# A change to a kernel

A Trainium2 kernel in raw Bass. Each change is traced through the code before it is run; then its result is given, and at the end why.

## The inputs

From the reference program:

~~~python
kernel_name = 'mk_adj_resnorm_d1_adj_r2_5a28fe'
_drawn_inputs = setup_inputs
def setup_inputs(seed: int=0):
    np.random.seed(seed)
    _w = jnp.asarray
    def _rec_inputs():
        import jax
        import jax.numpy as jnp
        _gk = jax.random.key(seed)
        x = 7.22e-05 + 1 * jax.random.normal(jax.random.fold_in(_gk, 1), (128, 128, 512), jnp.float32)
        _a = jax.random.bernoulli(jax.random.fold_in(_gk, 2), 0.125, (128, 128, 128))
        _a = jnp.logical_or(_a, jnp.swapaxes(_a, -1, -2))
        _a = jnp.logical_or(_a, jnp.eye(128, dtype=bool))
        _af = _a.astype(jnp.float32)
        _af = _af * jax.random.uniform(jax.random.fold_in(_gk, 3), (128, 128, 128), jnp.float32, 0.05, 4.42607)
        adj = _af
        return (x, adj)
    x, adj = _rec_inputs()
    def _L0_gnn_setup():
        import jax, jax.numpy as jnp
        import numpy as np
        NUM_HEADS = 16
        key = jax.random.key(seed)
        ks = jax.random.split(key, 7)
        B, N, D = (16, 256, 512)
        return {'x': jax.random.normal(ks[0], (B, N, D), dtype=jnp.float32), 'spatial_encoding': jax.random.normal(ks[1], (B, N, N), dtype=jnp.float32), 'edge_encoding': jax.random.normal(ks[2], (B, N, N), dtype=jnp.float32), 'Wq': jax.random.normal(ks[3], (D, D), dtype=jnp.float32) * D ** (-0.5), 'Wk': jax.random.normal(ks[4], (D, D), dtype=jnp.float32) * D ** (-0.5), 'Wv': jax.random.normal(ks[5], (D, D), dtype=jnp.float32) * D ** (-0.5), 'Wo': jax.random.normal(ks[6], (D, D), dtype=jnp.float32) * D ** (-0.5)}
    _L0_gnn_all = _L0_gnn_setup()
    _L0_gnn_in = {k: v for k, v in _L0_gnn_all.items() if k in ('Wq', 'Wk', 'Wv', 'Wo')}
    del _L0_gnn_all
    return {'x': x, 'adj': adj, 'L0_gnn_Wq': _L0_gnn_in['Wq'], 'L0_gnn_Wk': _L0_gnn_in['Wk'], 'L0_gnn_Wv': _L0_gnn_in['Wv'], 'L0_gnn_Wo': _L0_gnn_in['Wo']}
def setup_inputs(seed=0):
    import zlib
    import numpy as np
    out = dict(_drawn_inputs(seed))
    spreads = {}
    factors = {}
    for name, (base, spread) in spreads.items():
        noise = np.random.default_rng([zlib.crc32(name.encode()), seed]).standard_normal(out[name].shape)
        drawn = base * np.exp(spread * noise) if base else spread * noise
        out[name] = jnp.asarray(drawn.astype(out[name].dtype))
    for name, factor in factors.items():
        out[name] = (out[name] * factor).astype(out[name].dtype)
    return out
~~~

## The kernel

This version passes the check below. Parts that the changes do not touch are left out, as marked.

~~~python
from contextlib import ExitStack
import concourse.bass as bass
from concourse import mybir
F32 = mybir.dt.float32
F32R = mybir.dt.float32r
U8 = mybir.dt.uint8
I32 = mybir.dt.int32
ALU = mybir.AluOpType
ACT = mybir.ActivationFunctionType
AX = mybir.AxisListType
P = 128
GRAPHS = 128
NODES = 128
D = 512
HEADS = 16
HD = D // HEADS
CH = D // P
TILES = CH
TH = HEADS // TILES
GG = 4
GROUPS = GRAPHS // GG
PHASES = GROUPS * TILES
PAIR = 2
BANKS = 3
BLOCK = 32
BLOCKS = NODES // BLOCK
SCALE = float(D) ** -0.5
EPS = 1e-5
BIG = 3.0e38
INF = float("inf")
ORDER = "kqvo"
WEIGHT = {"q": 0, "k": 1, "v": 2, "o": 3}
PLAN = [[("k", 1, 0), ("q", 1, 0), ("v", 3, 0), ("o", 3, -2)],
# ... lines 34 to 36 left out
FIRST_PLAN = [[("q", 1, 0), ("v", 0, 0), ("v", 1, 0), ("v", 2, 0)],
# ... lines 38 to 40 left out
LAST_PLAN = [PLAN[0],
# ... lines 42 to 44 left out
BEFORE = [("k", 0, 0), ("q", 0, 0), ("k", 1, 0)]
O_LAG = GG + 1
LAST = PHASES - 1
AFTER = [("o", 0, -1), ("o", 1, -1), ("o", 2, -1), ("o", 3, -1)]
def slots(f):
    g, t = f // TILES, f % TILES
    if f < 0:
        plan, g = BEFORE, 0
    elif f == PHASES:
        plan = AFTER
    elif g == GROUPS - 1:
        plan = LAST_PLAN[t]
    else:
        plan = PLAN[t] if g else FIRST_PLAN[t]
    return [(kind, g + ahead, index) for kind, index, ahead in plan if g + ahead >= 0]
def count(kind, g, index):
    return GG * g + index + 1
def bank_uses():
    uses = [use for f in range(-1, PHASES) for use in slots(f)]
    return uses + [use for use in slots(PHASES) if use[2] != 1]
USES = bank_uses()
USE = {use: u for u, use in enumerate(USES)}
def o_slot(g, tile):
    return tile + TILES * (g % PAIR)
def window_chunk(f):
    g, t = f // TILES, f % TILES
    chunk = {3: (g + 2, 1), 0: (g + 1, 2), 1: (g + 1, 3)}.get(t)
    return chunk if chunk and 2 <= chunk[0] < GROUPS else None
def late_chunk(f):
    g, t = f // TILES, f % TILES
    return (g + 2, 0) if t == 2 and g + 2 < GROUPS else None
def loaded_chunk(f):
    g, t = f // TILES, f % TILES
    chunk = {1: (g + 2, 0), 2: (g + 2, 1), 3: (g + 2, 2), 0: (g + 1, 3)}[t]
    return chunk if 2 <= chunk[0] < GROUPS else None
def build(nc, xt_d, x_d, adj_d, wq_d, wk_d, wv_d, wo_d, out_d, blocks_d):
    ctx = ExitStack()
    with ctx:
        def sb(name, shape, dt=F32):
            return ctx.enter_context(nc.sbuf_tensor(name, shape, dt))
        def bank(name):
            return ctx.enter_context(nc.psum_tensor(name, [P, 512], F32))
        def sem(name):
            return ctx.enter_context(nc.semaphore(name))
# ... lines 89 to 98 left out
        neg_a = sb("neg_a", [P, GG, TH, NODES])
        e_sb = sb("e_sb", [P, GG, TH, NODES])
        e_b = sb("e_b", [P, GG * TH * NODES])
        e_t = sb("e_t", [P, GG * TH * NODES])
        o_hi = sb("o_hi", [P, PAIR * TILES, 512], F32R)
        o_lo = sb("o_lo", [P, PAIR * TILES, 512], F32R)
        ident = sb("ident", [P, P])
        constants = sb("constants", [P, 5])
        ones, eps, minus_half, one_and_half, minus_one = (constants[:, c:c + 1] for c in range(5))
        neg_max = sb("neg_max", [P, GG, TH])
        is_zero = sb("is_zero", [P, 2 * TH * NODES // 4], I32)
        folded_once = sb("folded_once", [P, 2 * TH, 16], I32)
        folded_twice = sb("folded_twice", [P, 2 * TH, 8], I32)
        folded = sb("folded", [P, 2, 2 * TH, 4], I32)
        all_zero = sb("all_zero", [P, 2, 2 * TH])
        sums = sb("sums", [P, GG, TH])
        recip = sb("recip", [P, GG, TH])
        nonzero = sb("nonzero", [P, GG, TH])
# ... lines 117 to 133 left out
        ps_o = bank("ps_o")
        consts = sem("consts")
        CONSTS = 11
# ... lines 137 to 142 left out
        x_loaded = [sem(f"x_loaded{i}") for i in range(GG)]
# ... lines 144 to 149 left out
        made = {kind: sem(f"{kind}_made") for kind in "qkvo"}
        v_copied = sem("v_copied")
        q_copied = sem("q_copied")
        k_copied = sem("k_copied")
        scores_done = sem("scores_done")
        biased = sem("biased")
        zero_step = sem("zero_step")
        folded_done = sem("folded_done")
        min_done = sem("min_done")
        exp_done = sem("exp_done")
        transposed = sem("transposed")
        saved = [sem(f"saved{half}") for half in range(2)]
        moved = sem("moved")
# ... lines 163 to 165 left out
        nonzero_done = sem("nonzero_done")
        recip_done = sem("recip_done")
        r_done = sem("r_done")
        normalised = sem("normalised")
        o_hi_done = sem("o_hi_done")
        o_lo_done = sem("o_lo_done")
        added = sem("added")
        stats_done = sem("stats_done")
# ... lines 174 to 181 left out
        xt_stage |= {(1, c): e_t[:, 512 * c:512 * (c + 1)] for c in range(CH)}
        def x_row(g, i):
            return v_sb[:, 1 - g % PAIR, i, :] if g == GROUPS - 1 else x_sb[:, i, :]
        def product_bank(kind, g, index):
            return ps_s[0] if (kind, g, index) == ("o", GROUPS - 1, 1) else ps_w[USE[kind, g, index] % BANKS]
        def turned_bank(i):
            return ps_s[(1, 2, 3, 1)[i]]
        def last_values_bank(half):
            return ps_s[2] if half else ps_o
        block = ctx.enter_context(nc.Block())
        @block.sync
        def _(sp):
            def stage_w(kind, c):
                sp.dma_start(w_stage[kind][:, c], {"q": wq_d, "v": wv_d, "o": wo_d}[kind][:, c]
                             ).then_inc(w_loaded[kind, c], 16)
            def stage_chunk(g, c):
                sp.dma_start(xt_stage[g, c], xt_d[g, c]).then_inc(xt_staged[g, c], 16)
            def load_chunk(chunk):
                if chunk is None:
                    return
                g, c = chunk
                if g > 2 or c >= 2:
                    before = CH * g + c - 2
                    sp.wait_ge(xt_hi_done, before + 1)
                    sp.wait_ge(xt_lo_done, before + 1 - CH)
                sp.dma_start(xt_raw[:, c % 2, :], xt_d[g, c]).then_inc(xt_loaded[c % 2], 16)
            def store(n):
                g, i = n // GG, n % GG
                if n >= 0:
                    sp.wait_ge(normed, n + 1)
                    sp.dma_start(out_d[g, :, i, :], x_row(g, i)).then_inc(stored[i], 16)
            def load_x(n):
                g, i = n // GG, n % GG
                if n < 0 or g == GROUPS - 1:
                    return
                if n == 0:
                    sp.wait_ge(w_hi_done, 4 * CH)
                    sp.wait_ge(wo_lo_done, CH)
                if g:
                    sp.wait_ge(stored[i], 16 * g)
                sp.dma_start(x_sb[:, i, :], x_d[g, :, i, :]).then_inc(x_loaded[i], 16)
            def save_blocks(f, half):
                sp.wait_ge(transposed, 2 * f + half + 1)
                sp.dma_start(blocks_d[f % 2, :, :, half], blocks_half[:, half]
                             ).then_inc(saved[half], 16)
# ... lines 227 to 249 left out
            for f in range(PHASES):
                g, t = f // TILES, f % TILES
                if f:
                    save_blocks(f - 1, 1)
                store(f - O_LAG - 2)
                load_x(f - GG)
                load_chunk(loaded_chunk(f))
                if t == 0 and g + 1 < GROUPS:
                    if g:
                        sp.wait_ge(biased, GG * f)
                    sp.dma_start(adj_sb[:, (g + 1) % PAIR], adj_d[g + 1]).then_inc(adj_loaded[(g + 1) % PAIR], 16)
                if f:
                    move_blocks(f - 1)
                if f == LAST - 1:
                    sp.wait_ge(values_done, GG * (GROUPS - 1))
                    sp.dma_start(v_sb[:, 1 - (GROUPS - 1) % PAIR], x_d[GROUPS - 1]).then_inc(last_x_loaded, 16)
                if f < LAST:
                    save_blocks(f, 0)
            for n in range(LAST - O_LAG - 1, GRAPHS):
                store(n)
            for i in range(GG):
                sp.wait_ge(stored[i], 16 * GROUPS)
        @block.gpsimd
        def _(pool):
# ... lines 274 to 284 left out
            pool.wait_ge(consts, CONSTS)
            def rest(out, whole, hi):
                return pool.tensor_tensor(out, whole, hi.bitcast(F32), ALU.subtract)
            def zeros(f, half):
                n = 2 * f + half
                rows = neg_a[:, 2 * half:2 * half + 2].rearrange("p i h n -> p (i h n)")
                pool.wait_ge(biased, GG * f + 2 * half + 2)
                if n:
                    pool.wait_ge(folded_done, n)
                pool.tensor_scalar(is_zero[:, :].bitcast(U8), rows, 0.0, None, ALU.is_equal).then_inc(zero_step, 1)
                words = is_zero[:, :].rearrange("p (r c) -> p r c", r=2 * TH)
                pool.wait_ge(zero_step, 3 * n + 1)
                pool.tensor_tensor(folded_once[:, :, :], words[:, :, 0:16], words[:, :, 16:32], ALU.add).then_inc(zero_step, 1)
                pool.wait_ge(zero_step, 3 * n + 2)
                pool.tensor_tensor(folded_twice[:, :, :], folded_once[:, :, 0:8], folded_once[:, :, 8:16],
                                   ALU.add).then_inc(zero_step, 1)
                if f:
                    pool.wait_ge(min_done, n - 1)
                pool.wait_ge(zero_step, 3 * n + 3)
                pool.tensor_tensor(folded[:, half], folded_twice[:, :, 0:4], folded_twice[:, :, 4:8],
                                   ALU.add).then_inc(folded_done, 1)
            def chunk_lo(chunk):
                if chunk:
                    g, c = chunk
                    pool.wait_ge(xt_hi_done, CH * g + c + 1)
                    rest(xt_lo[:, g % PAIR, c, :], xt_raw[:, c % 2, :], xt_hi[:, g % PAIR, c, :]).then_inc(xt_lo_done, 1)
            def ln(f, s):
                todo = slots(f)
                if not -len(todo) <= s < len(todo) or todo[s][0] != "o":
                    return
                _, g, i = todo[s]
                n = count("o", g, i)
                ve, minus_mean, y, vy, vyy, half, left = (ln_tmp[:, c:c + 1] for c in range(7))
                def own(c):
                    pool.wait_ge(pool_step, 8 * (n - 1) + c)
                if n > 1:
                    pool.wait_ge(rstd_done, n - 1)
                pool.wait_ge(mean_done, n)
                pool.tensor_tensor(ve, mean_var[:, i, 1:2], eps, ALU.add).then_inc(pool_step, 1)
                pool.tensor_tensor(minus_mean, mean_var[:, i, 0:1], minus_one, ALU.mult).then_inc(pool_step, 1)
                own(1)
                pool.tensor_tensor(y, ve, minus_half, ALU.pow).then_inc(pool_step, 1)
                own(3)
                pool.tensor_tensor(vy, ve, y, ALU.mult).then_inc(pool_step, 1)
                own(4)
                pool.tensor_tensor(vyy, vy, y, ALU.mult).then_inc(pool_step, 1)
                own(5)
                pool.tensor_tensor(half, vyy, minus_half, ALU.mult).then_inc(pool_step, 1)
                own(6)
                pool.tensor_tensor(left, half, one_and_half, ALU.add).then_inc(pool_step, 1)
                own(7)
                pool.tensor_tensor(rstd[:, i:i + 1], y, left, ALU.mult).then_inc(pool_step, 1)
                own(8)
                pool.tensor_tensor(shift[:, i:i + 1], minus_mean, rstd[:, i:i + 1], ALU.mult).then_inc(rstd_done, 1)
            def ln_two(g, half, call):
# ... lines 340 to 346 left out
                def own(c):
                    pool.wait_ge(pool_step, 8 * call + c)
                pool.wait_ge(rstd_done, n)
                pool.wait_ge(mean_done, n + 2)
                pool.tensor_tensor(ve, moments[:, :, 1], eps, ALU.add).then_inc(pool_step, 1)
                pool.tensor_tensor(minus_mean, moments[:, :, 0], minus_one, ALU.mult).then_inc(pool_step, 1)
                own(1)
                pool.tensor_tensor(y, ve, minus_half, ALU.pow).then_inc(pool_step, 1)
                own(3)
                pool.tensor_tensor(vy, ve, y, ALU.mult).then_inc(pool_step, 1)
                own(4)
                pool.tensor_tensor(vyy, vy, y, ALU.mult).then_inc(pool_step, 1)
                own(5)
                pool.tensor_tensor(half_vyy, vyy, minus_half, ALU.mult).then_inc(pool_step, 1)
                own(6)
                pool.tensor_tensor(left, half_vyy, one_and_half, ALU.add).then_inc(pool_step, 1)
                own(7)
                pool.tensor_tensor(to_rstd[:, two], y, left, ALU.mult).then_inc(pool_step, 1)
                own(8)
                pool.tensor_tensor(to_shift[:, two], minus_mean, to_rstd[:, two], ALU.mult).then_inc(rstd_done, 2)
            for c in range(CH):
                pool.wait_ge(xt_hi_done, CH + c + 1)
                rest(xt_lo[:, 1, c, :], xt_stage[1, c], xt_hi[:, 1, c, :]).then_inc(xt_lo_done, 1)
            for c in range(CH):
                pool.wait_ge(w_hi_done, 3 * CH + c + 1)
                rest(w_lo[:, WEIGHT["o"], c, :], w_stage["o"][:, c], w_hi[:, WEIGHT["o"], c, :]).then_inc(wo_lo_done, 1)
            for f in range(PHASES):
                chunk_lo(window_chunk(f))
                zeros(f, 0)
                zeros(f, 1)
                if f:
                    ln(f - 1, -1)
                chunk_lo(late_chunk(f))
# ... lines 380 to 383 left out
        def _(pe):
            def split_product(out, chunks, lhs_hi, lhs_lo, rhs_hi, rhs_lo, before=None, early=None):
                if before and early:
                    for c in range(chunks):
# ... lines 388 to 401 left out
            def wait_bank(u):
                if u >= BANKS:
                    kind, g, index = USES[u - BANKS]
                    free = {"k": k_copied, "q": q_copied, "v": v_copied, "o": added}[kind]
                    pe.wait_ge(free, count(kind, g, index))
            def weight_product(kind, g, index, before=None, early=None):
                u = USE[kind, g, index]
                wait_bank(u)
                out = product_bank(kind, g, index)[:, :]
                par = g % PAIR
                w, cols = WEIGHT[kind], slice(index * P, (index + 1) * P)
                if kind in "qk":
                    last = split_product(out, CH, lambda c: w_hi[:, w, c, cols], lambda c: w_lo[:, w, c, cols],
                                         lambda c: xt_hi[:, par, c, :], lambda c: xt_lo[:, par, c, :], before, early)
                elif kind == "v":
                    last = split_product(out, CH, lambda c: xt_hi[:, par, c, cols], lambda c: xt_lo[:, par, c, cols],
                                         lambda c: w_hi[:, w, c, :], lambda c: w_lo[:, w, c, :], before)
                else:
                    last = split_product(out, CH, lambda c: o_hi[:, o_slot(g, c), cols],
                                         lambda c: o_lo[:, o_slot(g, c), cols],
                                         lambda c: w_hi[:, w, c, :], lambda c: w_lo[:, w, c, :], before)
                last.then_inc(made[kind], 1)
            def first_product(kind, index):
                def early(c):
                    pe.wait_ge(xt_hi_done, c + 1)
                    pe.wait_ge(w_hi_done, c + 1)
                def before(c):
                    if kind == "k":
                        pe.wait_ge(xt0_lo_done, c + 1)
                    n = CH * ORDER.index(kind) + c + 1
                    pe.wait_ge(w_hi_done, n)
                    pe.wait_ge(w_lo_done, n)
                weight_product(kind, 0, index, before if index == 0 else None, early if kind == "k" else None)
            def turn(i):
                pe.wait_ge(biased, GG * PHASES)
                if i == GG - 1:
                    pe.wait_ge(turned_copied, 1)
                pe.wait_ge(normalised, 2 * LAST + i // 2 + 1)
                for h in range(TH):
                    last = pe.transpose(turned_bank(i)[:, h * P:(h + 1) * P], e_sb[:, i, h, :], ident[:, :])
                last.then_inc(turned, 1)
            def scores(f):
                pe.wait_ge(k_copied, f + 1)
                pe.wait_ge(q_copied, f + 1)
                if f:
                    pe.wait_ge(biased, GG * f)
                slot = f % TILES % 2
                for i in range(GG):
# ... lines 450 to 455 left out
            def values(f, quads, out):
                g, t = f // TILES, f % TILES
                if t == 0:
                    pe.wait_ge(v_copied, GG * (g + 1))
                if f:
                    pe.wait_ge(o_lo_done, f)
                if f < LAST:
                    pe.wait_ge(moved, 16 * BLOCKS * (f + 1))
                for i in quads:
                    if f == LAST:
                        pe.wait_ge(turned_copied, i + 1)
                    for h in range(TH):
                        cols = slice((TH * t + h) * HD, (TH * t + h + 1) * HD)
                        weights = t_plain[:, i, h, :] if f == LAST else t_blocks[:, :, i // 2, i % 2, h, :]
                        last = pe.matmul(out[HD * h:HD * (h + 1), i * P:(i + 1) * P],
                                         v_sb[:, g % PAIR, i, cols], weights, start=True, stop=True)
                last.then_inc(values_done, 1)
            def output(g, index):
                if index == 0:
                    if g == 0:
                        pe.wait_ge(w_hi_done, 4 * CH)
                        pe.wait_ge(wo_lo_done, CH)
                    pe.wait_ge(o_lo_done, TILES * (g + 1))
                weight_product("o", g, index)
            def last_output(index, tiles):
                g = GROUPS - 1
                w, cols, out = WEIGHT["o"], slice(index * P, (index + 1) * P), product_bank("o", g, index)[:, :]
                for c in tiles:
                    hi, lo = o_hi[:, o_slot(g, c), cols], o_lo[:, o_slot(g, c), cols]
                    pe.matmul(out, lo, w_hi[:, w, c, :], start=(c == 0), stop=False)
                    pe.matmul(out, hi, w_lo[:, w, c, :], start=False, stop=False)
                    last = pe.matmul(out, hi, w_hi[:, w, c, :], start=False, stop=(c == TILES - 1))
                return last
# ... lines 489 to 512 left out
            older, third, late = range(TILES - 2), (TILES - 2,), (TILES - 1,)
            pe.wait_ge(o_lo_done, LAST - 1)
            wait_bank(USE["o", GROUPS - 1, 0])
            last_output(0, older)
            pe.wait_ge(biased, GG * PHASES)
            last_output(1, older)
            wait_bank(USE["o", GROUPS - 1, 2])
# ... lines 520 to 522 left out
            turn(1)
            wait_bank(USE["o", GROUPS - 1, 3])
            last_output(3, older)
            pe.wait_ge(o_lo_done, LAST)
            last_output(0, third)
            last_output(1, third)
            values(LAST, (0, 1), last_values_bank(0))
            turn(2)
            turn(3)
            last_output(2, third)
            last_output(3, third)
            pe.wait_ge(o_lo_done, PHASES)
            last_output(0, late).then_inc(made["o"], 1)
            last_output(1, late).then_inc(made["o"], 1)
            values(LAST, (2, 3), last_values_bank(1))
            pe.wait_ge(o_lo_done, PHASES + 1)
            last_output(2, late).then_inc(made["o"], 1)
            last_output(3, late).then_inc(made["o"], 1)
        @block.scalar
        def _(act):
            def copy(out, in_, scale=1.0):
                return act.activation(out, in_, ACT.Copy, scale=scale)
            def take(f, s):
                todo = slots(f)
                if not -len(todo) <= s < len(todo) or todo[s][0] == "o":
                    return
                kind, g, index = todo[s]
                in_ = ps_w[USE[kind, g, index] % BANKS][:, :]
                act.wait_ge(made[kind], count(kind, g, index))
                if kind == "v":
                    copy(v_sb[:, g % PAIR, index, :], in_).then_inc(v_copied, 1)
                elif kind == "q":
                    copy(q_sb[:, index % 2, :], in_, SCALE).then_inc(q_copied, 1)
                else:
                    copy(k_sb[:, index % 2, :], in_).then_inc(k_copied, 1)
            def weight_hi(kind):
                for c in range(CH):
                    act.wait_ge(w_loaded[kind, c], 16)
                    copy(w_hi[:, WEIGHT[kind], c, :], w_stage[kind][:, c]).then_inc(w_hi_done, 1)
            def staged_hi(g, c):
                act.wait_ge(xt_staged[g, c], 16)
                copy(xt_hi[:, g, c, :], xt_stage[g, c]).then_inc(xt_hi_done, 1)
            def chunk_hi(chunk):
                if chunk:
                    g, c = chunk
                    if c == 0:
                        act.wait_ge(made["q"], TILES * (g - 1))
                    act.wait_ge(xt_loaded[c % 2], 16 * (2 * (g - 2) + c // 2 + 1))
                    copy(xt_hi[:, g % PAIR, c, :], xt_raw[:, c % 2, :]).then_inc(xt_hi_done, 1)
            def normalise(f, s):
                todo = slots(f)
                if -len(todo) <= s < len(todo) and todo[s][0] == "o":
                    _, g, i = todo[s]
                    n = count("o", g, i)
                    if f == LAST:
                        n = GG * (GROUPS - 1)
                    act.wait_ge(rstd_done, n)
                    row = x_row(g, i)
                    act.activation(row, row, ACT.Identity, scale=rstd[:, i:i + 1],
                                   bias=shift[:, i:i + 1]).then_inc(normed, 1)
            def normalise_last(i):
                act.wait_ge(rstd_done, GG * (GROUPS - 1) + 2 * (i // 2) + 2)
                row = x_row(GROUPS - 1, i)
                act.activation(row, row, ACT.Identity, scale=last_rstd[:, i:i + 1],
                               bias=last_shift[:, i:i + 1]).then_inc(normed, 1)
            def exps(f, i):
                if f and i % 2 == 0:
                    act.wait_ge(transposed, 2 * (f - 1) + i // 2 + 1)
                act.wait_ge(biased, count("t", f, i))
                for h in range(TH):
                    last = act.activation(e_sb[:, i, h, :], neg_a[:, i, h, :], ACT.Exp, scale=-1.0,
                                          bias=neg_max[:, i, h:h + 1], accum_out=sums[:, i, h:h + 1])
                last.then_inc(exp_done, 1)
            def turned_out(i):
                act.wait_ge(values_done, LAST)
                act.wait_ge(turned, i + 1)
                copy(t_plain[:, i].rearrange("p a b -> p (a b)"), turned_bank(i)[:, :]).then_inc(turned_copied, 1)
            def values_hi(f):
                g, t = f // TILES, f % TILES
                if g > 1:
                    act.wait_ge(made["o"], GG * (g - 1))
                act.wait_ge(values_done, f + 1)
                copy(o_hi[:, o_slot(g, t), :], ps_o[:, :]).then_inc(o_hi_done, 1)
            def values_hi_half(half):
                cols = slice(2 * P * half, 2 * P * (half + 1))
                bank = last_values_bank(half)
                act.wait_ge(made["o"], GG * (GROUPS - 2))
                act.wait_ge(values_done, PHASES + half)
                copy(o_hi[:, o_slot(GROUPS - 1, TILES - 1), cols], bank[:, cols]).then_inc(o_hi_done, 1)
            for c in range(CH):
                act.dma_start(w_stage["k"][:, c], wk_d[:, c]).then_inc(w_loaded["k", c], 16)
            for c in range(CH):
                staged_hi(0, c)
                act.wait_ge(w_loaded["k", c], 16)
                copy(w_hi[:, WEIGHT["k"], c, :], w_stage["k"][:, c]).then_inc(w_hi_done, 1)
            weight_hi("q")
            take(-1, 0)
# ... lines 620 to 622 left out
                staged_hi(1, c)
            take(-1, 2)
            for f in range(PHASES):
                if f > 1:
                    values_hi(f - 2)
                chunk_hi(window_chunk(f))
                if f == 0:
                    act.wait_ge(w_lo_done, 2 * CH)
                for i in range(GG):
                    exps(f, i)
                    if i % 2:
                        take(f, i // 2)
                if f == 0:
                    weight_hi("o")
                else:
                    normalise(f - 1, -1)
                chunk_hi(late_chunk(f))
                for s in range(2, len(slots(f))):
                    take(f, s)
            values_hi(LAST - 1)
            turned_out(0)
            turned_out(1)
# ... lines 645 to 653 left out
        def _(dve):
            def rest(out, whole, hi):
                return dve.tensor_tensor(out, whole, hi.bitcast(F32), ALU.subtract)
            def weight_lo(kind, c):
                dve.wait_ge(w_hi_done, CH * ORDER.index(kind) + c + 1)
                w = WEIGHT[kind]
                rest(w_lo[:, w, c, :], w_stage[kind][:, c], w_hi[:, w, c, :]).then_inc(w_lo_done, 1)
            def double_adj(g):
                dve.wait_ge(adj_loaded[g % PAIR], 16 * (g // PAIR + 1))
                adj = adj_sb[:, g % PAIR].rearrange("p a b -> p (a b)")
                dve.tensor_scalar(adj, adj, 2.0, None, ALU.mult).then_inc(adj_done, 1)
            def values_lo(f):
                g, t = f // TILES, f % TILES
                slot = o_slot(g, t)
                dve.wait_ge(o_hi_done, f + 1)
                rest(o_lo[:, slot, :], ps_o[:, :], o_hi[:, slot, :]).then_inc(o_lo_done, 1)
            def values_lo_half(half):
                cols = slice(2 * P * half, 2 * P * (half + 1))
                bank = last_values_bank(half)
                slot = o_slot(GROUPS - 1, TILES - 1)
                dve.wait_ge(o_hi_done, PHASES + half)
                rest(o_lo[:, slot, cols], bank[:, cols], o_hi[:, slot, cols]).then_inc(o_lo_done, 1)
            def add(f, s):
                todo = slots(f)
                if not -len(todo) <= s < len(todo) or todo[s][0] != "o":
                    return
                kind, g, i = todo[s]
                n = count(kind, g, i)
                row = x_row(g, i)
                if g < GROUPS - 1:
                    dve.wait_ge(x_loaded[i], 16 * (g + 1))
                elif i == 0:
                    dve.wait_ge(last_x_loaded, 16)
                dve.wait_ge(made["o"], n)
                dve.tensor_tensor(row, product_bank(kind, g, i)[:, :], row, ALU.add).then_inc(added, 1)
            def moments(f, s):
                todo = slots(f)
                if not -len(todo) <= s < len(todo) or todo[s][0] != "o":
                    return
                kind, g, i = todo[s]
                n = count(kind, g, i)
                dve.wait_ge(added, n)
                if n > 2:
                    dve.wait_ge(mean_done, n - 2)
                dve.bn_stats(ln_stats[:, i % 2], x_row(g, i)).then_inc(stats_done, 1)
                dve.wait_ge(stats_done, n)
                dve.bn_aggr((last_mean_var if g == GROUPS - 1 else mean_var)[:, i, :], ln_stats[:, i % 2]).then_inc(mean_done, 1)
            def bias(f):
                g = f // TILES
                dve.wait_ge(scores_done, f + 1)
                dve.wait_ge(adj_done, g + 1)
                if f:
                    dve.wait_ge(exp_done, GG * f)
                    dve.wait_ge(folded_done, 2 * f)
                for i in range(GG):
                    for h in range(TH):
                        last = dve.tensor_tensor_reduce(
                            out=neg_a[:, i, h, :], in0=ps_s[h][:, i * NODES:(i + 1) * NODES],
                            in1=adj_sb[:, g % PAIR, i, :], scale=-1.0, scalar=INF, op0=ALU.add, op1=ALU.min,
                            accum_out=neg_max[:, i, h:h + 1])
                    last.then_inc(biased, 1)
            def any_nonzero(f, half):
                n = 2 * f + half
                two = slice(2 * half, 2 * half + 2)
                if n:
                    dve.wait_ge(nonzero_done, n)
                dve.wait_ge(folded_done, n + 1)
                dve.tensor_reduce(all_zero[:, half], folded[:, half].bitcast(U8), AX.X, ALU.add).then_inc(min_done, 1)
                if f:
                    dve.wait_ge(r_done, n - 1)
                dve.wait_ge(min_done, n + 1)
                dve.tensor_scalar(nonzero[:, two].rearrange("p i h -> p (i h)"), all_zero[:, half], float(NODES), None,
                                  ALU.not_equal).then_inc(nonzero_done, 1)
            def reciprocals(f, half):
                n = 2 * f + half
                two = slice(2 * half, 2 * half + 2)
                if f:
                    dve.wait_ge(r_done, n - 1)
                dve.wait_ge(exp_done, GG * f + 2 * half + 2)
                dve.reciprocal(recip[:, two], sums[:, two]).then_inc(recip_done, 1)
            def normalise(f, half):
                n = 2 * f + half
                two = slice(2 * half, 2 * half + 2)
                if f:
                    dve.wait_ge(normalised, 2 * (f - 1) + half + 1)
                dve.wait_ge(recip_done, n + 1)
                dve.wait_ge(nonzero_done, n + 1)
                dve.scalar_tensor_tensor(out=r_inv[:, two], in0=recip[:, two], scalar=0.0, in1=nonzero[:, two],
                                         op0=ALU.max, op1=ALU.mult).then_inc(r_done, 1)
                dve.wait_ge(r_done, n + 1)
                dve.scalar_tensor_tensor(out=e_sb[:, two].rearrange("p i h n -> p (i h) n"),
                                         in0=e_sb[:, two].rearrange("p i h n -> p (i h) n"), scalar=BIG,
                                         in1=r_inv[:, two].rearrange("p i h -> p (i h)").unsqueeze(2
                                         ).to_broadcast([P, 2 * TH, NODES]),
                                         op0=ALU.min, op1=ALU.mult).then_inc(normalised, 1)
            def turn_blocks(f, half):
                if f:
                    dve.wait_ge(saved[half], 16 * f)
                dve.wait_ge(normalised, 2 * f + half + 1)
                dve.transpose(blocks[:, half],
                              e_sb[:, 2 * half:2 * half + 2].rearrange("p i h (b j) -> p (i h) b j", b=BLOCKS)
                              ).then_inc(transposed, 1)
            for c in range(CH):
                dve.wait_ge(xt_hi_done, c + 1)
                rest(xt_lo[:, 0, c, :], xt_stage[0, c], xt_hi[:, 0, c, :]).then_inc(xt0_lo_done, 1)
                weight_lo("k", c)
            for c in range(CH):
# ... lines 761 to 763 left out
            double_adj(0)
            dve.wait_ge(xt0_lo_done, CH)
            for f in range(PHASES):
                if f:
                    add(f - 1, -1)
                bias(f)
                if f:
                    moments(f - 1, -1)
                if f > 1:
                    values_lo(f - 2)
                if f % TILES == TILES - 1 and f < LAST:
                    double_adj(f // TILES + 1)
                for half in range(2):
                    any_nonzero(f, half)
                    reciprocals(f, half)
                    normalise(f, half)
                    if f < LAST:
# ... lines 781 to 792 left out
def kernel(x, adj, L0_gnn_Wq, L0_gnn_Wk, L0_gnn_Wv, L0_gnn_Wo):
# ... lines 794 to 797 left out
    def turned(w):
        return np.ascontiguousarray(np.asarray(w).T.reshape(CH, P, D).transpose(1, 0, 2))
# ... lines 800 to 810 left out
    aps = [nc.dram_tensor(name, a.shape, F32, kind="ExternalInput").ap() for name, a in arrays.items()]
    out = nc.dram_tensor("out", [GROUPS, NODES, GG, D], F32, kind="ExternalOutput").ap()
    blocks = nc.dram_tensor("blocks", [2, P, BLOCKS, 2, 2 * TH * BLOCK], F32, kind="Internal").ap()
# ... lines 814 to 818 left out
~~~

## The check

Each version is built for the chip and then run in the instruction-level simulator with its race detector on. The run must end, and the outputs must be finite and agree with the reference within bounds. A version can fail by a data race, a semaphore race, a deadlock, NaN or inf, wrong values, a read of memory that it has not written, or a refusal by the build. The simulator fills memory that was never written with NaN and refuses most reads of bytes that still belong to an earlier tile.

## Change 1, to the kernel above

~~~diff
--- before.py
+++ after.py
@@ -3,8 +3,6 @@
 from concourse import mybir
 F32 = mybir.dt.float32
 F32R = mybir.dt.float32r
-U8 = mybir.dt.uint8
-I32 = mybir.dt.int32
 ALU = mybir.AluOpType
 ACT = mybir.ActivationFunctionType
 AX = mybir.AxisListType
@@ -45,6 +43,7 @@
 BEFORE = [("k", 0, 0), ("q", 0, 0), ("k", 1, 0)]
 O_LAG = GG + 1
 LAST = PHASES - 1
+LATE_O = GRAPHS - GG - 2
 AFTER = [("o", 0, -1), ("o", 1, -1), ("o", 2, -1), ("o", 3, -1)]
 def slots(f):
     g, t = f // TILES, f % TILES
@@ -100,17 +99,16 @@
         e_sb = sb("e_sb", [P, GG, TH, NODES])
         e_b = sb("e_b", [P, GG * TH * NODES])
         e_t = sb("e_t", [P, GG * TH * NODES])
+        y_sb = sb("y_sb", [P, 512])
+        o_sb = sb("o_sb", [P, 512])
         o_hi = sb("o_hi", [P, PAIR * TILES, 512], F32R)
         o_lo = sb("o_lo", [P, PAIR * TILES, 512], F32R)
         ident = sb("ident", [P, P])
         constants = sb("constants", [P, 5])
         ones, eps, minus_half, one_and_half, minus_one = (constants[:, c:c + 1] for c in range(5))
         neg_max = sb("neg_max", [P, GG, TH])
-        is_zero = sb("is_zero", [P, 2 * TH * NODES // 4], I32)
-        folded_once = sb("folded_once", [P, 2 * TH, 16], I32)
-        folded_twice = sb("folded_twice", [P, 2 * TH, 8], I32)
-        folded = sb("folded", [P, 2, 2 * TH, 4], I32)
-        all_zero = sb("all_zero", [P, 2, 2 * TH])
+        neg_min = sb("neg_min", [P, GG, TH])
+        abs_max = sb("abs_max", [P, GG, TH])
         sums = sb("sums", [P, GG, TH])
         recip = sb("recip", [P, GG, TH])
         nonzero = sb("nonzero", [P, GG, TH])
@@ -153,9 +151,8 @@
         k_copied = sem("k_copied")
         scores_done = sem("scores_done")
         biased = sem("biased")
-        zero_step = sem("zero_step")
-        folded_done = sem("folded_done")
         min_done = sem("min_done")
+        abs_done = sem("abs_done")
         exp_done = sem("exp_done")
         transposed = sem("transposed")
         saved = [sem(f"saved{half}") for half in range(2)]
@@ -167,6 +164,10 @@
         recip_done = sem("recip_done")
         r_done = sem("r_done")
         normalised = sem("normalised")
+        o_copied = sem("o_copied")
+        values_copied = sem("values_copied")
+        last_added = sem("last_added")
+        last_lo_done = sem("last_lo_done")
         o_hi_done = sem("o_hi_done")
         o_lo_done = sem("o_lo_done")
         added = sem("added")
@@ -251,8 +252,8 @@
                 g, t = f // TILES, f % TILES
                 if f:
                     save_blocks(f - 1, 1)
-                store(f - O_LAG - 2)
-                load_x(f - GG)
+                store(f - O_LAG - 3)
+                load_x(f - O_LAG)
                 load_chunk(loaded_chunk(f))
                 if t == 0 and g + 1 < GROUPS:
                     if g:
@@ -265,7 +266,7 @@
                     sp.dma_start(v_sb[:, 1 - (GROUPS - 1) % PAIR], x_d[GROUPS - 1]).then_inc(last_x_loaded, 16)
                 if f < LAST:
                     save_blocks(f, 0)
-            for n in range(LAST - O_LAG - 1, GRAPHS):
+            for n in range(LAST - O_LAG - 2, GRAPHS):
                 store(n)
             for i in range(GG):
                 sp.wait_ge(stored[i], 16 * GROUPS)
@@ -285,29 +286,23 @@
             pool.wait_ge(consts, CONSTS)
             def rest(out, whole, hi):
                 return pool.tensor_tensor(out, whole, hi.bitcast(F32), ALU.subtract)
-            def zeros(f, half):
-                n = 2 * f + half
-                rows = neg_a[:, 2 * half:2 * half + 2].rearrange("p i h n -> p (i h n)")
-                pool.wait_ge(biased, GG * f + 2 * half + 2)
-                if n:
-                    pool.wait_ge(folded_done, n)
-                pool.tensor_scalar(is_zero[:, :].bitcast(U8), rows, 0.0, None, ALU.is_equal).then_inc(zero_step, 1)
-                words = is_zero[:, :].rearrange("p (r c) -> p r c", r=2 * TH)
-                pool.wait_ge(zero_step, 3 * n + 1)
-                pool.tensor_tensor(folded_once[:, :, :], words[:, :, 0:16], words[:, :, 16:32], ALU.add).then_inc(zero_step, 1)
-                pool.wait_ge(zero_step, 3 * n + 2)
-                pool.tensor_tensor(folded_twice[:, :, :], folded_once[:, :, 0:8], folded_once[:, :, 8:16],
-                                   ALU.add).then_inc(zero_step, 1)
-                if f:
-                    pool.wait_ge(min_done, n - 1)
-                pool.wait_ge(zero_step, 3 * n + 3)
-                pool.tensor_tensor(folded[:, half], folded_twice[:, :, 0:4], folded_twice[:, :, 4:8],
-                                   ALU.add).then_inc(folded_done, 1)
             def chunk_lo(chunk):
                 if chunk:
                     g, c = chunk
                     pool.wait_ge(xt_hi_done, CH * g + c + 1)
                     rest(xt_lo[:, g % PAIR, c, :], xt_raw[:, c % 2, :], xt_hi[:, g % PAIR, c, :]).then_inc(xt_lo_done, 1)
+            def add(f, s):
+                todo = slots(f)
+                if todo[s][0] == "o":
+                    _, g, i = todo[s]
+                    row = x_row(g, i)
+                    pool.wait_ge(x_loaded[i], 16 * (g + 1))
+                    pool.wait_ge(o_copied, count("o", g, i))
+                    pool.tensor_tensor(row, y_sb[:, :], row, ALU.add).then_inc(added, 1)
+            def values_lo(f):
+                pool.wait_ge(values_copied, f + 1)
+                rest(o_lo[:, o_slot(f // TILES, f % TILES), :], o_sb[:, :], o_hi[:, o_slot(f // TILES, f % TILES), :]
+                     ).then_inc(o_lo_done, 1)
             def ln(f, s):
                 todo = slots(f)
                 if not -len(todo) <= s < len(todo) or todo[s][0] != "o":
@@ -371,9 +366,11 @@
                 pool.wait_ge(w_hi_done, 3 * CH + c + 1)
                 rest(w_lo[:, WEIGHT["o"], c, :], w_stage["o"][:, c], w_hi[:, WEIGHT["o"], c, :]).then_inc(wo_lo_done, 1)
             for f in range(PHASES):
+                if f:
+                    add(f - 1, -1)
                 chunk_lo(window_chunk(f))
-                zeros(f, 0)
-                zeros(f, 1)
+                if f > 1:
+                    values_lo(f - 2)
                 if f:
                     ln(f - 1, -1)
                 chunk_lo(late_chunk(f))
@@ -402,8 +399,11 @@
             def wait_bank(u):
                 if u >= BANKS:
                     kind, g, index = USES[u - BANKS]
-                    free = {"k": k_copied, "q": q_copied, "v": v_copied, "o": added}[kind]
-                    pe.wait_ge(free, count(kind, g, index))
+                    free = {"k": k_copied, "q": q_copied, "v": v_copied, "o": o_copied}[kind]
+                    n = count(kind, g, index)
+                    if kind == "o" and n > LATE_O:
+                        free, n = last_added, n - LATE_O
+                    pe.wait_ge(free, n)
             def weight_product(kind, g, index, before=None, early=None):
                 u = USE[kind, g, index]
                 wait_bank(u)
@@ -457,8 +457,10 @@
                 g, t = f // TILES, f % TILES
                 if t == 0:
                     pe.wait_ge(v_copied, GG * (g + 1))
-                if f:
-                    pe.wait_ge(o_lo_done, f)
+                if f == LAST:
+                    pe.wait_ge(last_lo_done, 1)
+                elif f:
+                    pe.wait_ge(values_copied, f)
                 if f < LAST:
                     pe.wait_ge(moved, 16 * BLOCKS * (f + 1))
                 for i in quads:
@@ -523,7 +525,7 @@
             turn(1)
             wait_bank(USE["o", GROUPS - 1, 3])
             last_output(3, older)
-            pe.wait_ge(o_lo_done, LAST)
+            pe.wait_ge(last_lo_done, 1)
             last_output(0, third)
             last_output(1, third)
             values(LAST, (0, 1), last_values_bank(0))
@@ -531,11 +533,11 @@
             turn(3)
             last_output(2, third)
             last_output(3, third)
-            pe.wait_ge(o_lo_done, PHASES)
+            pe.wait_ge(last_lo_done, 2)
             last_output(0, late).then_inc(made["o"], 1)
             last_output(1, late).then_inc(made["o"], 1)
             values(LAST, (2, 3), last_values_bank(1))
-            pe.wait_ge(o_lo_done, PHASES + 1)
+            pe.wait_ge(last_lo_done, 3)
             last_output(2, late).then_inc(made["o"], 1)
             last_output(3, late).then_inc(made["o"], 1)
         @block.scalar
@@ -544,12 +546,18 @@
                 return act.activation(out, in_, ACT.Copy, scale=scale)
             def take(f, s):
                 todo = slots(f)
-                if not -len(todo) <= s < len(todo) or todo[s][0] == "o":
+                if not -len(todo) <= s < len(todo):
                     return
                 kind, g, index = todo[s]
+                if kind == "o" and count(kind, g, index) > LATE_O:
+                    return
                 in_ = ps_w[USE[kind, g, index] % BANKS][:, :]
                 act.wait_ge(made[kind], count(kind, g, index))
-                if kind == "v":
+                if kind == "o":
+                    if g or index:
+                        act.wait_ge(added, count(kind, g, index) - 1)
+                    copy(y_sb[:, :], in_).then_inc(o_copied, 1)
+                elif kind == "v":
                     copy(v_sb[:, g % PAIR, index, :], in_).then_inc(v_copied, 1)
                 elif kind == "q":
                     copy(q_sb[:, index % 2, :], in_, SCALE).then_inc(q_copied, 1)
@@ -603,6 +611,11 @@
                     act.wait_ge(made["o"], GG * (g - 1))
                 act.wait_ge(values_done, f + 1)
                 copy(o_hi[:, o_slot(g, t), :], ps_o[:, :]).then_inc(o_hi_done, 1)
+                if f < LAST - 1:
+                    if f:
+                        act.wait_ge(o_lo_done, f)
+                    act.wait_ge(o_hi_done, f + 1)
+                    copy(o_sb[:, :], ps_o[:, :]).then_inc(values_copied, 1)
             def values_hi_half(half):
                 cols = slice(2 * P * half, 2 * P * (half + 1))
                 bank = last_values_bank(half)
@@ -623,6 +636,8 @@
                 staged_hi(1, c)
             take(-1, 2)
             for f in range(PHASES):
+                if f and slots(f - 1)[-1][0] == "o":
+                    take(f - 1, -1)
                 if f > 1:
                     values_hi(f - 2)
                 chunk_hi(window_chunk(f))
@@ -635,10 +650,12 @@
                 if f == 0:
                     weight_hi("o")
                 else:
-                    normalise(f - 1, -1)
+                    normalise(f - 2, -1)
                 chunk_hi(late_chunk(f))
                 for s in range(2, len(slots(f))):
-                    take(f, s)
+                    if slots(f)[s][0] != "o":
+                        take(f, s)
+            normalise(LAST - 1, -1)
             values_hi(LAST - 1)
             turned_out(0)
             turned_out(1)
@@ -663,16 +680,15 @@
                 adj = adj_sb[:, g % PAIR].rearrange("p a b -> p (a b)")
                 dve.tensor_scalar(adj, adj, 2.0, None, ALU.mult).then_inc(adj_done, 1)
             def values_lo(f):
-                g, t = f // TILES, f % TILES
-                slot = o_slot(g, t)
+                slot = o_slot(f // TILES, f % TILES)
                 dve.wait_ge(o_hi_done, f + 1)
-                rest(o_lo[:, slot, :], ps_o[:, :], o_hi[:, slot, :]).then_inc(o_lo_done, 1)
+                rest(o_lo[:, slot, :], ps_o[:, :], o_hi[:, slot, :]).then_inc(last_lo_done, 1)
             def values_lo_half(half):
                 cols = slice(2 * P * half, 2 * P * (half + 1))
                 bank = last_values_bank(half)
                 slot = o_slot(GROUPS - 1, TILES - 1)
                 dve.wait_ge(o_hi_done, PHASES + half)
-                rest(o_lo[:, slot, cols], bank[:, cols], o_hi[:, slot, cols]).then_inc(o_lo_done, 1)
+                rest(o_lo[:, slot, cols], bank[:, cols], o_hi[:, slot, cols]).then_inc(last_lo_done, 1)
             def add(f, s):
                 todo = slots(f)
                 if not -len(todo) <= s < len(todo) or todo[s][0] != "o":
@@ -685,14 +701,17 @@
                 elif i == 0:
                     dve.wait_ge(last_x_loaded, 16)
                 dve.wait_ge(made["o"], n)
-                dve.tensor_tensor(row, product_bank(kind, g, i)[:, :], row, ALU.add).then_inc(added, 1)
+                dve.tensor_tensor(row, product_bank(kind, g, i)[:, :], row, ALU.add).then_inc(last_added, 1)
             def moments(f, s):
                 todo = slots(f)
                 if not -len(todo) <= s < len(todo) or todo[s][0] != "o":
                     return
                 kind, g, i = todo[s]
                 n = count(kind, g, i)
-                dve.wait_ge(added, n)
+                if n > LATE_O:
+                    dve.wait_ge(last_added, n - LATE_O)
+                else:
+                    dve.wait_ge(added, n)
                 if n > 2:
                     dve.wait_ge(mean_done, n - 2)
                 dve.bn_stats(ln_stats[:, i % 2], x_row(g, i)).then_inc(stats_done, 1)
@@ -704,7 +723,7 @@
                 dve.wait_ge(adj_done, g + 1)
                 if f:
                     dve.wait_ge(exp_done, GG * f)
-                    dve.wait_ge(folded_done, 2 * f)
+                    dve.wait_ge(abs_done, f)
                 for i in range(GG):
                     for h in range(TH):
                         last = dve.tensor_tensor_reduce(
@@ -712,18 +731,19 @@
                             in1=adj_sb[:, g % PAIR, i, :], scale=-1.0, scalar=INF, op0=ALU.add, op1=ALU.min,
                             accum_out=neg_max[:, i, h:h + 1])
                     last.then_inc(biased, 1)
-            def any_nonzero(f, half):
-                n = 2 * f + half
-                two = slice(2 * half, 2 * half + 2)
-                if n:
-                    dve.wait_ge(nonzero_done, n)
-                dve.wait_ge(folded_done, n + 1)
-                dve.tensor_reduce(all_zero[:, half], folded[:, half].bitcast(U8), AX.X, ALU.add).then_inc(min_done, 1)
-                if f:
-                    dve.wait_ge(r_done, n - 1)
-                dve.wait_ge(min_done, n + 1)
-                dve.tensor_scalar(nonzero[:, two].rearrange("p i h -> p (i h)"), all_zero[:, half], float(NODES), None,
-                                  ALU.not_equal).then_inc(nonzero_done, 1)
+            def any_nonzero(f):
+                dve.wait_ge(biased, GG * (f + 1))
+                dve.tensor_reduce(neg_min[:, :].rearrange("p a b -> p (a b)"),
+                                  neg_a[:, :].rearrange("p a b c -> p (a b) c"), AX.X, ALU.max).then_inc(min_done, 1)
+                if f:
+                    dve.wait_ge(nonzero_done, f)
+                dve.wait_ge(min_done, f + 1)
+                dve.scalar_tensor_tensor(out=abs_max[:, :], in0=neg_max[:, :], scalar=-1.0, in1=neg_min[:, :],
+                                         op0=ALU.mult, op1=ALU.max).then_inc(abs_done, 1)
+                if f:
+                    dve.wait_ge(r_done, 2 * f)
+                dve.wait_ge(abs_done, f + 1)
+                dve.tensor_scalar(nonzero[:, :], abs_max[:, :], 0.0, None, ALU.is_gt).then_inc(nonzero_done, 1)
             def reciprocals(f, half):
                 n = 2 * f + half
                 two = slice(2 * half, 2 * half + 2)
@@ -737,7 +757,7 @@
                 if f:
                     dve.wait_ge(normalised, 2 * (f - 1) + half + 1)
                 dve.wait_ge(recip_done, n + 1)
-                dve.wait_ge(nonzero_done, n + 1)
+                dve.wait_ge(nonzero_done, f + 1)
                 dve.scalar_tensor_tensor(out=r_inv[:, two], in0=recip[:, two], scalar=0.0, in1=nonzero[:, two],
                                          op0=ALU.max, op1=ALU.mult).then_inc(r_done, 1)
                 dve.wait_ge(r_done, n + 1)
@@ -764,17 +784,13 @@
             double_adj(0)
             dve.wait_ge(xt0_lo_done, CH)
             for f in range(PHASES):
-                if f:
-                    add(f - 1, -1)
                 bias(f)
                 if f:
                     moments(f - 1, -1)
-                if f > 1:
-                    values_lo(f - 2)
                 if f % TILES == TILES - 1 and f < LAST:
                     double_adj(f // TILES + 1)
+                any_nonzero(f)
                 for half in range(2):
-                    any_nonzero(f, half)
                     reciprocals(f, half)
                     normalise(f, half)
                     if f < LAST:
~~~

### Trace

1. Hunks in order.
   - `U8` and `I32` go; `LATE_O = GRAPHS - GG - 2` = 122 comes.
   - SBUF: `y_sb`, `o_sb`, `neg_min` and `abs_max` come; `is_zero`, the `folded*` buffers and `all_zero` go.
   - Semaphores: `zero_step` and `folded_done` go; `abs_done`, `o_copied`, `values_copied`, `last_added` and `last_lo_done` come.
   - SP: `store(f - O_LAG - 3)`, `load_x(f - O_LAG)`, and the tail from `LAST - O_LAG - 2`.
   - Pool: `zeros` goes; `add` and `values_lo` come.
   - PE: bank release and `ps_o` release use the new semaphores; the tail waits on `last_lo_done`.
   - ACT: `take` copies "o" products to `y_sb`, `values_hi` copies `ps_o` to `o_sb`, and `normalise` runs one phase later.
   - DVE: the calls `add(f - 1, -1)` and `values_lo(f - 2)` leave the loop, `bias` waits on `abs_done`, and `any_nonzero` is rewritten for a whole phase.

2. Zero test. Is it the same predicate? `neg_max` is the minimum of `neg_a` and `neg_min` its maximum, so max(-min, max) > 0 exactly when some element is nonzero. Waits: the reduce waits `biased` 4(f+1), the combine waits `min_done` f+1, and the compare waits `abs_done` f+1. Reuse: `neg_min` at f follows `abs_done` f (in `bias`), `abs_max` follows `nonzero_done` f, and `nonzero` follows `r_done` 2f. `normalise` waits `nonzero_done` f+1 for both halves. The removed Pool reads of `neg_a` took `folded_done` with them, and `abs_done` covers the DVE reader that replaces them. The values hold.

3. "o" numbering. `PLAN[0]` puts ("o", 3, -2) in phase 4g: count 4(g-2)+4 = f-4, zero-based index f-5. Phase 126 therefore has index 121, count 122 = `LATE_O`. The rest of `PLAN` and `LAST_PLAN` is left out. `normalise` at `f == LAST` waits for `rstd_done` 4·31 = 124, which agrees with counts 123 and 124 lying in phase 127, while `AFTER` at g = 32 holds only group 31.

4. `y_sb`. ACT waits `added` n-1, copies, and increments `o_copied` to n; Pool waits `o_copied` n, adds, and increments `added` to n. For n = 1 there is no wait and none is needed. For n = 50 the copy follows `added` 49. The last is n = 122. The reader is finished before each overwrite. Pool reads SBUF only, so its operands are legal.

5. Bank release. "o" at or below 122 uses `o_copied`. Counts 123 and 124 use `last_added` 1 and 2. `("o",31,2)` comes three uses after `("o",30,2)`, so it waits for 1; `("o",31,3)` waits for 2. `moments` uses the same offset, up to 6. These agree.

6. `ps_o` and `o_sb`. Does PE overwrite `ps_o` early? `values(f)` waits `values_copied` f, and that increment follows `act.wait_ge(o_hi_done, f + 1)` and the second read of `ps_o`. At f = 126 the wait is 126, met by the copies for phases 0 to 125. At f = 127 it is `last_lo_done` 1, from the phase 126 remainder. Pool's `values_lo` also runs for phases 0 to 125, so `o_lo_done` ends at 126 and PE's wait for `LAST - 1` = 126 is met. The copy to `o_sb` waits `o_lo_done` f, so Pool has read the earlier contents. The halves raise `last_lo_done` to 2 and 3.

7. ACT `normalise(f - 2, -1)`. At f = 1, `slots(-1)` ends in "k", so nothing happens. At f = 127 it handles phase 125, and the added `normalise(LAST - 1, -1)` handles 126. No row is skipped. Index k is normalised in ACT iteration k+7 and `store(k)` comes in SP iteration k+8, so the shifted store still trails its producer.

8. SP stores. The loop reaches `store(127 - 8)` = `store(119)`. The tail starts at 127 - 5 - 2 = 120 and runs to 127. Every index 0 to 127 is stored once.

9. SP loads. Does the shift of `load_x` have a matching tail? With `load_x(f - GG)` the loop reached 127 - 4 = 123. With `load_x(f - O_LAG)`:
   - f = 5 gives n = 0, the first load;
   - f = 60 gives n = 55 (g = 13, i = 3);
   - f = 127 gives n = 122 (g = 30, i = 2).

   Index 123 is g = 30, i = 3. It is below group 31, so `g == GROUPS - 1` does not excuse it. The loads after the loop were not extended: the tail contains only `store(n)`. The other late load, `x_d[GROUPS - 1]` into `v_sb`, covers group 31 only and signals `last_x_loaded`.

10. Can something else raise `x_loaded[3]`? Its increments come from n = 3, 7, ..., 119: 30 loads, final value 480. SP lines 227 to 249 are left out; `move_blocks`, which the phase loop calls, likely only moves blocks, the rest stands before the phase loop, and a load of index 123 has to follow the store of index 119. That store needs `normed` 120, and SP is in the loop by then. No printed DMA supplies it.

11. The consumer. The add for ("o", 30, 3) has `if g < GROUPS - 1: dve.wait_ge(x_loaded[i], 16 * (g + 1))`, which is `x_loaded[3]` ≥ 496. With 480 the wait never ends. If the slot were served by Pool's `add`, its wait `pool.wait_ge(x_loaded[i], 16 * (g + 1))` is the same 496. The call in the DVE tail is left out, but row 123 must be added for `last_added` to reach 2, and PE's `wait_bank` for ("o", 31, 3) needs that 2.

12. Consequence. DVE stops in the add for index 123, so `mean_done` never reaches 124, `ln_two` on Pool waits (its own lines are partly left out, but `mean_done` n+2 is printed), and `rstd_done` 124 stays away. ACT `normalise` at LAST does not finish, and SP `store(122)` waits for `normed` 123. SP is blocked behind a store and has no load queued that could release DVE.

13. Earlier faults? The Pool rows wait for `x_loaded`. Index m is loaded in SP iteration m+5 and added in Pool iteration m+6. The reload waits `stored[i]` 16g from `store(m - 4)`, issued in iteration m+4, so the steady state moves. `rstd` and `shift` reuse stays ordered through `normed`, `stored`, `x_loaded`, `added` and `mean_done`. SBUF adds 4,096 bytes for two rows and drops more than 1,024, a small net growth.

14. Weighing. The copies, the new counters and the zero test appear ordered. The one certain fault is the missing load of index 123: a wait for 496 on a semaphore that stops at 480, on every schedule. No earlier race or wrong value was found. The forecast is a hang near the end of the run.

Verdict before the run: it deadlocks (chance of passing: 4 in 100).

### Result

The version deadlocked.

~~~text
DeadlockException: Deadlock detected!
simulate(): machine quiescent with 38 timeline(s) still parked — deadlock:
  core 0 I-17060: parked on SemWait { wait: SyncWait { sync_type: semaphore, id: 166, ant_name: Some("last_added"), wait_mode: sem_ge_imm, wait_value: Some(2), wait_reg: None }, receive_overhead_ns: 29 }
  core 0 I-22402: parked on SemWait { wait: SyncWait { sync_type: semaphore, id: 159, ant_name: Some("values_done"), wait_mode: sem_ge_imm, wait_value: Some(128), wait_reg: None }, receive_overhead_ns: 8 }
  core 0 I-2378: parked on SemWait { wait: SyncWait { sync_type: semaphore, id: 175, ant_name: Some("normed"), wait_mode: sem_ge_imm, wait_value: Some(123), wait_reg: None }, receive_overhead_ns: 0 }
  core 0 I-29775: parked on SemWait { wait: SyncWait { sync_type: semap
~~~

## Trying a fix

Steps 9 and 11 found it. `last_added` 2 is PE's wait for the absent add; `values_done` 128 is ACT's in `values_hi_half(0)`, behind PE; `normed` 123 is SP's `store(122)`. The fourth entry is cut at `semap`. The repair must supply load 123 before that store.

~~~diff
--- before.py
+++ after.py
@@ -267,4 +267,5 @@
                 if f < LAST:
                     save_blocks(f, 0)
+            load_x(LAST - O_LAG + 1)
             for n in range(LAST - O_LAG - 2, GRAPHS):
                 store(n)
~~~

The new call loads index 123 and brings `x_loaded[3]` to 496. Its wait, `stored[3]` at 480, needs only `store(119)`, already issued in the last loop pass, so no cycle arises and the row is free. No buffer or semaphore is added. The remaining risk is a fault in the end of the run, never reached before: the last additions, `ln_two` and the left-out DVE and ACT lines. Their printed counts agree, so a pass is likely. Chance of passing: 88 in 100.

The patched version passed the check.

The pass confirms that the load of index 123 was what the end of the run lacked; no hidden second fault showed in the simulator, and a chip was not tried. The patch cures the fault and gives up nothing of the change. The reading of ACT's wait relies on left-out tail lines, and so does that of the absent add, since the call in the DVE tail is not printed.

## Why change 1 failed

A wait for at least a count ends only if enough increments are issued. The rule follows from the code: the add of a row below group 31 waits for 16 * (g + 1), so each such row needs its own load. Before the change, `load_x(f - GG)` reached index 123 in the last pass of the loop, so no load was needed after it. A chip would be harmed as well, since the Trainium skill's page on debugging hangs lists unsatisfiable semaphore waits as a cause of hangs (not run).

The trace in hindsight. Steps 9 to 11 decided it, and their counts hold: last index 122, and 30 loads on `x_loaded[3]`. Step 5 rested on a use order partly left out, step 11 on the unprinted DVE tail, and step 12 on the unprinted ACT tail and on `ln_two`. Step 12 did not name the link through which ACT likely stopped, its wait for the values product of the last phase. The deadlock alone did not test the new copies or the zero test to the end; the patched version's pass does so in the simulator.

To carry over. When a software-pipelined call inside a loop is delayed by one or more iterations, recompute its last index and check that the tail issues what fell off, for loads as well as for stores.
